# A change to a kernel

A Trainium2 kernel in raw Bass. Each change is traced through the code before it is run; then its result is given, and at the end why.

## The inputs

From the reference program:

~~~python
kernel_name = 'mk_perceiver_d4_seqx_r4_10b2f4'
~~~

The reference program's inputs, by name, type and shape:

~~~text
x: float32 [16, 64, 256]
ctx_512: float32 [16, 1024, 128]
L0_xattn_Wq: float32 [256, 1024]
L0_xattn_Wk: float32 [128, 1024]
L0_xattn_Wv: float32 [128, 1024]
L0_xattn_Wo: float32 [1024, 256]
L0_xattn_bo: float32 [256]
L0_attn_W: float32 [256, 512]
L0_ffn_W_fc: float32 [1024, 256]
L0_ffn_b_fc: float32 [1024]
L0_ffn_A_fc: float32 [16, 256]
L0_ffn_B_fc: float32 [1024, 16]
L0_ffn_W_proj: float32 [256, 1024]
L0_ffn_b_proj: float32 [256]
L0_ffn_A_proj: float32 [16, 1024]
L0_ffn_B_proj: float32 [256, 16]
L1_xattn_ln1_g: float32 [256]
L1_xattn_ln1_b: float32 [256]
L1_xattn_ln2_g: float32 [256]
L1_xattn_ln2_b: float32 [256]
L1_xattn_a1_wq: float32 [16, 256, 32]
L1_xattn_a1_wk: float32 [16, 256, 32]
L1_xattn_a1_wv: float32 [16, 256, 32]
L1_xattn_a1_li1_w: float32 [512, 256]
L1_xattn_a1_li1_b: float32 [256]
L1_xattn_a1_lnx_g: float32 [256]
L1_xattn_a1_lnx_b: float32 [256]
L1_xattn_a1_lny_g: float32 [256]
L1_xattn_a1_lny_b: float32 [256]
L1_xattn_a1_ln3_g: float32 [256]
L1_xattn_a1_ln3_b: float32 [256]
L1_xattn_a1_li2_w: float32 [256, 1024]
L1_xattn_a1_li2_b: float32 [1024]
L1_xattn_a1_li3_w: float32 [1024, 256]
L1_xattn_a1_li3_b: float32 [256]
L1_xattn_a2_wq: float32 [16, 256, 32]
L1_xattn_a2_wk: float32 [16, 128, 32]
L1_xattn_a2_wv: float32 [16, 128, 32]
L1_xattn_a2_li1_w: float32 [512, 256]
L1_xattn_a2_li1_b: float32 [256]
L1_xattn_a2_lnx_g: float32 [256]
L1_xattn_a2_lnx_b: float32 [256]
L1_xattn_a2_lny_g: float32 [128]
L1_xattn_a2_lny_b: float32 [128]
L1_xattn_a2_ln3_g: float32 [256]
L1_xattn_a2_ln3_b: float32 [256]
L1_xattn_a2_li2_w: float32 [256, 1024]
L1_xattn_a2_li2_b: float32 [1024]
L1_xattn_a2_li3_w: float32 [1024, 256]
L1_xattn_a2_li3_b: float32 [256]
L1_attn_q_w: float32 [256, 256]
L1_attn_k_w: float32 [256, 256]
L1_attn_v_w: float32 [256, 256]
L1_attn_out_w: float32 [256, 256]
L1_attn_out_b: float32 [256]
L1_ffn_router_w: float32 [256, 8]
L1_ffn_router_b: float32 [8]
L1_ffn_w1: float32 [8, 256, 1024]
L1_ffn_b1: float32 [8, 1024]
L1_ffn_w2: float32 [8, 1024, 256]
L1_ffn_b2: float32 [8, 256]
L2_xattn_ln1_g: float32 [256]
L2_xattn_ln1_b: float32 [256]
L2_xattn_ln2_g: float32 [256]
L2_xattn_ln2_b: float32 [256]
L2_xattn_a1_wq: float32 [16, 256, 32]
L2_xattn_a1_wk: float32 [16, 256, 32]
L2_xattn_a1_wv: float32 [16, 256, 32]
L2_xattn_a1_li1_w: float32 [512, 256]
L2_xattn_a1_li1_b: float32 [256]
L2_xattn_a1_lnx_g: float32 [256]
L2_xattn_a1_lnx_b: float32 [256]
L2_xattn_a1_lny_g: float32 [256]
L2_xattn_a1_lny_b: float32 [256]
L2_xattn_a1_ln3_g: float32 [256]
L2_xattn_a1_ln3_b: float32 [256]
L2_xattn_a1_li2_w: float32 [256, 1024]
L2_xattn_a1_li2_b: float32 [1024]
L2_xattn_a1_li3_w: float32 [1024, 256]
L2_xattn_a1_li3_b: float32 [256]
L2_xattn_a2_wq: float32 [16, 256, 32]
L2_xattn_a2_wk: float32 [16, 128, 32]
L2_xattn_a2_wv: float32 [16, 128, 32]
L2_xattn_a2_li1_w: float32 [512, 256]
L2_xattn_a2_li1_b: float32 [256]
L2_xattn_a2_lnx_g: float32 [256]
L2_xattn_a2_lnx_b: float32 [256]
L2_xattn_a2_lny_g: float32 [128]
L2_xattn_a2_lny_b: float32 [128]
L2_xattn_a2_ln3_g: float32 [256]
L2_xattn_a2_ln3_b: float32 [256]
L2_xattn_a2_li2_w: float32 [256, 1024]
L2_xattn_a2_li2_b: float32 [1024]
L2_xattn_a2_li3_w: float32 [1024, 256]
L2_xattn_a2_li3_b: float32 [256]
L2_attn_key: float32 [512, 2, 256]
L2_attn_value: float32 [512, 2, 256]
L2_attn_mag_q: float32 []
L2_attn_dir_q: float32 [256, 256]
L2_attn_A_q: float32 [8, 256]
L2_attn_B_q: float32 [256, 8]
L2_attn_bias_q: float32 [256]
L2_attn_mag_v: float32 []
L2_attn_dir_v: float32 [256, 256]
L2_attn_A_v: float32 [8, 256]
L2_attn_B_v: float32 [256, 8]
L2_attn_bias_v: float32 [256]
L2_attn_k_w: float32 [256, 256]
L2_attn_k_b: float32 [256]
L2_attn_out_w: float32 [256, 256]
L2_attn_out_b: float32 [256]
L2_ffn_gate_w: float32 [8, 256]
L2_ffn_w_gate: float32 [8, 128, 256]
L2_ffn_w_up: float32 [8, 128, 256]
L2_ffn_w_down: float32 [8, 256, 128]
L3_xattn_Wq: float32 [256, 256]
L3_xattn_bq: float32 [256]
L3_xattn_Wk: float32 [128, 256]
L3_xattn_bk: float32 [256]
L3_xattn_Wv: float32 [128, 256]
L3_xattn_bv: float32 [256]
L3_xattn_Wo: float32 [256, 256]
L3_xattn_bo: float32 [256]
L3_attn_mask: bool [512, 512]
L3_attn_Wq: float32 [256, 256]
L3_attn_bq: float32 [256]
L3_attn_Wk: float32 [256, 256]
L3_attn_bk: float32 [256]
L3_attn_Wv: float32 [256, 256]
L3_attn_bv: float32 [256]
L3_attn_Wo: float32 [256, 256]
L3_attn_bo: float32 [256]
L3_ffn_clip_x: float32 [1]
L3_ffn_clip_down: float32 [1]
L3_ffn_w_gate: float32 [704, 256]
L3_ffn_w_up: float32 [704, 256]
L3_ffn_w_down: float32 [256, 704]
~~~

## The kernel

This version passes the check below. Parts that the changes do not touch are left out, as marked.

~~~python
from contextlib import ExitStack, contextmanager
import numpy as np
import concourse.bass as bass
from concourse import mybir
F32 = mybir.dt.float32
F32R = mybir.dt.float32r
I32 = mybir.dt.int32
BF16 = mybir.dt.bfloat16
ALU = mybir.AluOpType
ACT = mybir.ActivationFunctionType
AX = mybir.AxisListType
RMAX = bass.bass_isa.ReduceOp.max
RADD = bass.bass_isa.ReduceOp.add
P = 128
B, S, D = 16, 64, 256
TOK = B * S
NT = TOK // P
KD = D // P
H = 16
CTX, CD = 1024, 128
KT = CTX // P
BANK = 512
HALVES = TOK // BANK
# ... lines 24 to 26 left out
UPPER_BITS = -(1 << 12)
MAGIC = 1.5 * 2.0 ** 23
E1, F1 = 8, 1024
# ... lines 30 to 34 left out
def constants():
# ... lines 36 to 47 left out
    at, cols = {}, 0
    for name, a in parts.items():
        at[name] = (cols, a.shape[1])
# ... lines 51 to 57 left out
    def __init__(self, eng, done, turn=0, steps=0):
        self.eng, self.done, self.base, self.n = eng, done, turn * steps, 0
# ... lines 60 to 65 left out
def stage(c, name, *signals, loads=()):
    nc = c.nc
    c.stages += 1
    sems = [c.spare.pop() if c.spare else nc.alloc_semaphore(f"signal_{c.stages}_{s}")
            for s in signals + ("landed",) * bool(loads)]
    with nc.Block(f"s{c.stages}_{name}") as block:
        if loads:
            landed = sems[-1]
            @block.sync
            def _(sp):
                for dst, src in loads:
                    sp.dma_start(dst, src).then_inc(landed, 16)
                sp.wait_ge(landed, 16 * len(loads))
# ... lines 79 to 83 left out
def wait(eng, signal, value):
    if not (isinstance(value, int) and value <= 0):
        eng.wait_ge(signal, value)
def turns(eng, n, body):
    body(0)
    with eng.Fori(1, n) as i:
        body(i)
# ... lines 91 to 95 left out
        last = nc.vector.bn_stats(c.stats[:, t, :], src[:, t, :])
# ... lines 97 to 99 left out
        last = nc.vector.bn_aggr(c.moments[:, t, :], c.stats[:, t, :])
# ... lines 101 to 106 left out
def norm_rows(c, name, src, dst, gamma=None, beta=None, loads=()):
# ... lines 108 to 111 left out
        def _(act):
            root(c, act, NT, varied, rooted, 0)
# ... lines 114 to 128 left out
            def _(pool):
                for t in range(1, NT, 2):
                    pool.wait_ge(gained, t + 1)
                    nc.gpsimd.tensor_tensor(dst[:, t, :], dst[:, t, :], beta, ALU.add)
def norm_T(c, name, src, outs, regroup=False, loads=()):
# ... lines 134 to 137 left out
        def _(dve):
            moments(c, dve, InOrder(dve, vector_done), src, NT, varied, rooted, 0)
            for t in range(NT):
                nc.vector.tensor_scalar(c.normed[:, t, :], src[:, t, :], c.moments[:, t, 0:1],
                                        c.rstd[:, t:t + 1], ALU.subtract, ALU.mult).then_inc(normed, 1)
        @block.tensor
        def _(pe):
            for t in range(NT):
                pe.wait_ge(normed, t + 1)
                for k in range(KD):
                    last = nc.tensor.transpose(c.ps[:, t, k * P:(k + 1) * P],
                                               c.normed[:, t, k * P:(k + 1) * P], c.ident)
                last.then_inc(turned, 1)
# ... lines 151 to 168 left out
def project_T(c, name, projections, loads=()):
    nc = c.nc
    with stage(c, name, "summed", "drained", loads=loads) as (block, summed, drained):
# ... lines 172 to 186 left out
        def _(act):
            at = 0
            for w, kc, srcT, n, dst, func, bias in projections:
                for m in range(n):
                    for half in range(HALVES):
# ... lines 192 to 196 left out
                        else:
                            nc.scalar.activation(out, c.ps[:, at % 8, :], func,
                                                 bias=bias[:, m:m + 1]).then_inc(drained, 1)
                        at += 1
def project_rows(c, name, srcT, kc, w, n, dst, base=None, bias=None):
    nc = c.nc
    with stage(c, name, "summed", "added") as (block, summed, added):
        @block.tensor
        def _(pe):
            for t in range(NT):
                for k in range(kc):
                    last = nc.tensor.matmul(c.ps[:, t, 0:n], srcT[:, k, t * P:(t + 1) * P], w[:, k, 0:n], start=(k == 0), stop=(k == kc - 1))
                last.then_inc(summed, 1)
        @block.vector
        def _(dve):
            done = 0
            for t in range(NT):
# ... lines 214 to 218 left out
                first = base[:, t, 0:n] if base is not None else bias[:, 0:n]
# ... lines 220 to 229 left out
        def _(pe):
            for t in range(NT):
                for k in range(KD):
                    last = nc.tensor.transpose(c.ps[:, t, k * P:(k + 1) * P], srcT[:, k, t * P:(t + 1) * P], c.ident)
                last.then_inc(turned, 1)
        @block.vector
        def _(dve):
            for t in range(NT):
                dve.wait_ge(turned, t + 1)
                nc.vector.tensor_tensor(dst[:, t, :], c.ps[:, t, 0:D], base[:, t, :], ALU.add)
# ... lines 240 to 243 left out
        def _(dve):
            nc.vector.tensor_tensor(dst[:], a[:], b[:], ALU.add)
GROUPS = 4
PER = H // GROUPS
def token_attention(c, name, dh, qT, kT, v, oT, heads, apart=None, after=None, linear=None, regrouped=False):
# ... lines 249 to 259 left out
    ps = c.ps.rearrange("p n (h k) -> p n h k", h=PER)
# ... lines 261 to 263 left out
    with stage(c, name, "q_owned", "scored", "maxed", "expd", "weighed", "turned", "kept", "summed", "totalled", "inverted",
# ... lines 265 to 275 left out
        def _(pool):
            def own(i):
                wait(pool, scored, GROUPS * i)
                for ch in range(nch):
                    last = nc.gpsimd.tensor_tensor(
                        q_own[:, ch * hpc:(ch + 1) * hpc, :],
                        qT[:, ch, bass.ts(i, P)].unsqueeze(1).to_broadcast([P, hpc, P]),
                        heads.unsqueeze(2).to_broadcast([P, hpc, P]), ALU.mult)
                last.then_inc(q_owned, 1)
            turns(pool, NT, own)
# ... lines 286 to 366 left out
        def _(act):
            def weigh(i, g):
# ... lines 369 to 373 left out
                for h in range(g * PER, (g + 1) * PER):
                    last = nc.scalar.activation(plain[:, h, :], ps[:, g, h % PER, :], ACT.Exp,
                                                bias=negmax[:, h:h + 1], accum_out=total[:, h:h + 1])
# ... lines 377 to 393 left out
            def first(i):
# ... lines 395 to 401 left out
        def _(dve):
            for h in range(H):
                nc.vector.tensor_scalar(dst[:, h, :], wkT[:, h // hpc, :], heads[:, h % hpc:h % hpc + 1], None, ALU.mult)
# ... lines 405 to 433 left out
        def _(dve):
            for h in range(H):
                nc.vector.tensor_scalar(qp[:, :, h, :], qT[:, h // hpc, :].rearrange("p (b q) -> p b q", q=S),
                                        heads[:, h % hpc:h % hpc + 1], None, ALU.mult)
TILES = 8
STEPS = 2 * TILES
def context_attention(c, name, qp, ctxT, rows, gamma=None, beta=None, wk=None, bk=None):
# ... lines 441 to 456 left out
    PIECES, PIECE_AT = 4, 2
# ... lines 458 to 462 left out
    with stage(c, name, "landed0", "landed1", "keys_made", "keysummed", "scaled_keys", "q_masked", "keys_masked", "q_ready", "keys_ready", "scored", "maxed", "weighed", "turned_lo",
# ... lines 464 to 466 left out
        landed = (landed0, landed1)
        def all_turns(eng, body):
            body(0, True, False)
            with eng.Fori(1, B // 2 - 1) as j:
                body(j, False, False)
            body(B // 2 - 1, False, True)
        @block.sync
        def _(sp):
            def turn(j, first, last):
                for a in range(2):
                    if not first:
                        sp.wait_ge(summed, TILES * (2 * j + a - 1))
                    sp.dma_start(keysT[:, a, :], ctxT[2 * j + a]).then_inc(landed[a], 16)
                    sp.dma_start(values[:, a, :, :], rows[2 * j + a]).then_inc(landed[a], 16)
            all_turns(sp, turn)
        @block.gpsimd
        def _(pool):
            def lower(src, upper, dst, ready):
                nc.gpsimd.tensor_tensor(dst, src, upper, ALU.subtract).then_inc(ready, 1)
            def turn(j, first, last):
# ... lines 487 to 506 left out
        def _(pe):
# ... lines 508 to 515 left out
            def scores(j, n):
                a = n // TILES % 2
                if n % TILES == 0:
                    pe.wait_ge(q_masked, 4 * j + 2 * (n // TILES) + 2)
                    pe.wait_ge(q_ready, 2 * j + n // TILES + 1)
                    pieces = PIECES if direct else 1
# ... lines 522 to 525 left out
                for q, keys in ((0, (0, 1)), (1, (0,))):
                    for half in range(CTX // BANK):
                        cols = slice(half * BANK, (half + 1) * BANK)
# ... lines 529 to 533 left out
            def turn_probs(j, n, last):
# ... lines 535 to 537 left out
                for bank, ts, kept, turned in ((0, LO, kept_lo, turned_lo), (1, HI, kept_hi, turned_hi)):
                    wait(pe, kept, STEPS * j + n)
                    for t in range(ts.start, ts.stop):
                        put = nc.tensor.transpose(turnPS[:, bank, (t % 4) * P:(t % 4 + 1) * P],
# ... lines 542 to 557 left out
            def turn(j, first, last):
                if first:
                    for m in range(PIECES * direct):
                        wait(pe, keys_made, m - 1)
                        key_piece(j, 0, m, m % 2)
                    wait(pe, keys_made, PIECES * direct)
                    scores(j, 0)
                for n in range(STEPS):
# ... lines 566 to 572 left out
                    if direct and 0 <= n % TILES - PIECE_AT < PIECES and not (last and n >= TILES):
                        pe.wait_ge(kept_lo, STEPS * j + n + 1)
# ... lines 575 to 581 left out
        def _(dve):
            def upper(src, masked, dst, signal, before):
                nc.vector.tensor_scalar(masked.bitcast(I32), src.bitcast(I32), UPPER_BITS, None,
                                        ALU.bitwise_and).then_inc(signal, 1)
                dve.wait_ge(signal, 2 * before + 1)
                nc.vector.tensor_copy(dst, masked).then_inc(signal, 1)
            def mask_queries(j, n):
                b = 2 * j + n // TILES
                wait(dve, q_ready, b)
                if direct:
                    wait(dve, keys_ready, PIECES * b)
                    wait(dve, keys_masked, 2 * PIECES * b)
                upper(qflat[:, b, :], q_upper, q_cut[:, n // TILES % 2, 0, :], q_masked, b)
            def mask_keys(j, n):
# ... lines 596 to 599 left out
                else:
                    dve.wait_ge(landed[a], 32 * (j + n // STEPS) + 32)
                wait(dve, keys_ready, b)
# ... lines 603 to 615 left out
            def row_max(j, n):
                dve.wait_ge(scored, STEPS * j + n + 1)
                wait(dve, weighed, STEPS * j + n - 1)
                nc.vector.tensor_reduce(small[:, 0, n % 2:n % 2 + 1], scorePS[:, n % 2, :], AX.X, ALU.max,
                                        negate=True).then_inc(maxed, 1)
            def keep_lo(j, n):
                dve.wait_ge(turned_lo, STEPS * j + n + 1)
                wait(dve, summed, STEPS * j + n - 1)
                nc.vector.tensor_copy(probsT[:, n % 2, LO, :],
                                      turnPS[:, 0, :].rearrange("p (t m) -> p t m", t=4)).then_inc(kept_lo, 1)
            def scale(j, n):
                dve.wait_ge(weighed, STEPS * j + n + 1)
                nc.vector.reciprocal(small[:, 2, n % 2:n % 2 + 1], small[:, 1, n % 4:n % 4 + 1]).then_inc(inverted, 1)
                dve.wait_ge(inverted, STEPS * j + n + 1)
                dve.wait_ge(summed, STEPS * j + n + 1)
                wait(dve, flipped, STEPS * j + n - 1)
                nc.vector.tensor_scalar(outn[:, n % 2, :], sumPS[:, 0:P],
                                        small[:, 2, n % 2:n % 2 + 1], None, ALU.mult).then_inc(scaled, 1)
            def turn(j, first, last):
# ... lines 635 to 660 left out
        def _(act):
            def make_keys(j, n, m, bank):
                at = PIECES * (2 * j + n // TILES) + m
                act.wait_ge(keysummed, at + 1)
                wait(act, keys_ready, at - 1)
                nc.scalar.activation(made[:, m % 2, :], turnPS[:, bank, :], ACT.Identity,
                                     bias=bk[:, m // 2:m // 2 + 1]).then_inc(keys_made, 1)
            def weigh(j, n):
                act.wait_ge(maxed, STEPS * j + n + 1)
                wait(act, turned_hi, STEPS * j + n - 1)
                wait(act, inverted, STEPS * j + n - 3)
                nc.scalar.activation(probs[:, n % 2, :], scorePS[:, n % 2, :], ACT.Exp,
                                     bias=small[:, 0, n % 2:n % 2 + 1],
                                     accum_out=small[:, 1, n % 4:n % 4 + 1]).then_inc(weighed, 1)
            def keep_hi(j, n):
                act.wait_ge(turned_hi, STEPS * j + n + 1)
                wait(act, summed, STEPS * j + n - 1)
                nc.scalar.activation(probsT[:, n % 2, HI, :], turnPS[:, 1, :].rearrange("p (t m) -> p t m", t=4),
                                     ACT.Copy).then_inc(kept_hi, 1)
            def store(j, n):
                act.wait_ge(flipped, STEPS * j + n + 1)
                a, r = n // TILES, n % TILES
                out = qflat[:, 2 * j + a, r * P:(r + 1) * P]
                src = flipPS[:, 0:P]
                if affine:
                    nc.scalar.activation(out, src, ACT.Identity, scale=gamma, bias=beta).then_inc(stored, 1)
                else:
                    nc.scalar.activation(out, src, ACT.Copy).then_inc(stored, 1)
            def turn(j, first, last):
                if first:
                    for m in range(PIECES * direct):
                        make_keys(j, 0, m, m % 2)
# ... lines 693 to 702 stand in the diff
                    store(j, STEPS - 2)
                    store(j, STEPS - 1)
            all_turns(act, turn)
def head_values(c, name, wv, nch, hpc, dh, qp, oT, bias=None):
    nc = c.nc
    own = c.work[:, 0:H * P].rearrange("p (h m) -> p h m", h=H)
    nb = BANK // S
    with stage(c, name, "zeroed", "owned", "summed", "drained") as (block, zeroed, owned, summed, drained):
        @block.vector
        def _(dve):
            nc.vector.memset(c.work[:, 0:H * P], 0.0).then_inc(zeroed, 1)
            dve.wait_ge(zeroed, 1)
            for h in range(H):
                at = (h % hpc) * dh
                nc.vector.tensor_copy(own[:, h, at:at + dh], wv[:, h * dh:(h + 1) * dh]).then_inc(owned, 1)
        @block.tensor
        def _(pe):
            at = 0
            for ch in range(nch):
                pe.wait_ge(owned, (ch + 1) * hpc)
                for half in range(HALVES):
# ... lines 724 to 733 left out
        def _(act):
            at = 0
            for ch in range(nch):
                for half in range(HALVES):
# ... lines 738 to 741 left out
                    else:
                        nc.scalar.activation(out, c.ps[:, at % 8, :], ACT.Identity,
                                             bias=bias[:, ch:ch + 1]).then_inc(drained, 1)
                    at += 1
def norm_context(c, rows, rows_n, keysT_n, loads=()):
# ... lines 747 to 749 left out
    raw = w[:, 0:4096].rearrange("p (a t d) -> p a t d", a=2, t=T2)
# ... lines 751 to 753 left out
    with stage(c, "norm_context", "landed0", "landed1", "vector_done", "varied", "rooted", "normed", "turned", "kept",
# ... lines 755 to 757 left out
        landed, rows_out, keys_out = (landed0, landed1), (rows_out0, rows_out1), (keys_out0, keys_out1)
        TURNS = B // 4
        @block.sync
        def _(sp):
            def turn(j):
                for a in range(2):
                    wait(sp, normed, 2 * j + a - 1)
                    sp.dma_start(raw[:, a, :, :].rearrange("p (b t) d -> p b t d", b=2),
                                 rows[bass.ds(2 * (2 * j + a), 2)].rearrange("b p t d -> p b t d")).then_inc(landed[a], 16)
            turns(sp, TURNS, turn)
        @block.vector
        def _(dve):
            def turn(j):
                for a in range(2):
                    dve.wait_ge(landed[a], 16 * j + 16)
# ... lines 773 to 775 left out
                    wait(dve, rows_out[a], 16 * j)
                    wait(dve, turned, 2 * j + a - 1)
# ... lines 778 to 784 left out
        def _(pe):
            def turn(j):
                for a in range(2):
                    pe.wait_ge(normed, 2 * j + a + 1)
                    wait(pe, kept, 2 * j + a - 1)
                    for t in range(T2):
                        last = nc.tensor.transpose(c.ps[:, 4 * a + t // 4, (t % 4) * P:(t % 4 + 1) * P],
                                                   unit[:, a, t, :], c.ident)
                    last.then_inc(turned, 1)
            turns(pe, TURNS, turn)
        @block.scalar
        def _(act):
            def turn(j):
                for a in range(2):
# ... lines 799 to 803 left out
                    wait(act, keys_out[a], 16 * j)
# ... lines 805 to 813 left out
def gated_scan(c, hg, outT):
    nc = c.nc
    hidden, gate = hg[:, 0:2, :], hg[:, 2:4, :]
# ... lines 817 to 821 left out
    with stage(c, "gated_scan", "gates_ready", "vector_done") as (block, gates_ready, vector_done):
        @block.scalar
        def _(act):
            nc.scalar.activation(sig_h, hidden, ACT.Sigmoid).then_inc(gates_ready, 1)
            nc.scalar.activation(take, gate, ACT.Sigmoid).then_inc(gates_ready, 1)
            nc.scalar.activation(keep, gate, ACT.Sigmoid, scale=-1.0).then_inc(gates_ready, 1)
# ... lines 828 to 838 left out
def fake_quant_lora(c, name, w, flat, kc, n, a_rows, b_T):
# ... lines 840 to 844 left out
    with stage(c, name, "vector_done", "maxed", "shared", "summed") as (block, vector_done, maxed, shared, summed):
        @block.tensor
        def _(pe):
            for k in range(kc):
                for m in range(per):
                    nc.tensor.matmul(c.ps[:, (k * per + m) % 8, 0:width], a_rows[:, k * P:(k + 1) * P],
                                     b_T[:, m * width:(m + 1) * width], start=True, stop=True).then_inc(summed, 1)
        @block.gpsimd
        def _(pool):
            pool.wait_ge(maxed, 1)
            nc.gpsimd.partition_all_reduce(c.scal[:, 1:2], c.scal[:, 0:1], P, RMAX).then_inc(shared, 1)
        @block.vector
        def _(dve):
            chain = InOrder(dve, vector_done)
            nc.vector.tensor_reduce(c.scal[:, 0:1], flat, AX.X, ALU.max, apply_absolute_value=True).then_inc(maxed, 1)
# ... lines 860 to 868 left out
            for k in range(kc):
                for m in range(per):
                    part = w[:, k, m * width:(m + 1) * width]
                    nc.vector.scalar_tensor_tensor(out=part, in0=c.ps[:, (k * per + m) % 8, 0:width], scalar=2.0,
                                                   in1=part, op0=ALU.mult, op1=ALU.add)
def dora(c, name, vT, a_rows, b_T, mag):
    nc = c.nc
    flat = vT.rearrange("p k n -> p (k n)")
    with stage(c, name, "summed", "vector_done", "squared", "added", "shared") as (
            block, summed, vector_done, squared, added, shared):
        @block.tensor
        def _(pe):
            for k in range(KD):
                nc.tensor.matmul(c.ps[:, k, 0:D], a_rows[:, k * P:(k + 1) * P], b_T, start=True, stop=True).then_inc(summed, 1)
        @block.gpsimd
        def _(pool):
            pool.wait_ge(squared, 1)
            nc.gpsimd.partition_all_reduce(c.scal[:, 5:6], c.scal[:, 0:1], P, RADD).then_inc(added, 1)
        @block.scalar
        def _(act):
            act.wait_ge(added, 1)
            nc.scalar.activation(c.scal[:, 2:3], c.scal[:, 5:6], ACT.Sqrt).then_inc(shared, 1)
        @block.vector
        def _(dve):
            chain = InOrder(dve, vector_done)
            dve.wait_ge(summed, KD)
            chain(nc.vector.tensor_tensor(vT, vT, c.ps[:, 0:KD, 0:D], ALU.add))
            chain(nc.vector.tensor_tensor(c.work[:, 0:KD * D], flat, flat, ALU.mult))
            nc.vector.tensor_reduce(c.scal[:, 0:1], c.work[:, 0:KD * D], AX.X, ALU.add).then_inc(squared, 1)
# ... lines 898 to 902 left out
def route(c, name, logits, gates, gatesT, top, soft):
# ... lines 904 to 912 left out
    with stage(c, name, "vector_done", "shifted", "weighed", "gated", "turned") as (
            block, vector_done, shifted, weighed, gated, turned):
        @block.vector
        def _(dve):
            chain = InOrder(dve, vector_done)
            chain(nc.vector.tensor_reduce(one, logits, AX.X, ALU.max))
            if soft:
                nc.vector.tensor_tensor(prob, logits, wide(one), ALU.subtract).then_inc(shifted, 1)
# ... lines 921 to 940 left out
            if soft:
# ... lines 942 to 945 left out
                nc.vector.tensor_tensor(gates, prob, wide(two), ALU.mult).then_inc(gated, 1)
            else:
                dve.wait_ge(weighed, 1)
                nc.vector.scalar_tensor_tensor(out=gates, in0=rank, scalar=float(top), in1=wide(two),
                                               op0=ALU.is_lt, op1=ALU.mult).then_inc(gated, 1)
            for half in range(HALVES):
                dve.wait_ge(turned, half + 1)
                nc.vector.tensor_copy(gatesT[:, half * BANK:(half + 1) * BANK], c.ps[0:E, half, :])
        @block.scalar
        def _(act):
            act.wait_ge(shifted, 1)
            if soft:
                nc.scalar.activation(prob, prob, ACT.Exp).then_inc(weighed, 1)
            else:
                nc.scalar.activation(two, two, ACT.Sigmoid).then_inc(weighed, 1)
        @block.tensor
        def _(pe):
            pe.wait_ge(gated, 1)
            for half in range(HALVES):
                for t in range(4):
                    last = nc.tensor.transpose(c.ps[0:E, half, t * P:(t + 1) * P], gates[:, 4 * half + t, :], c.ident)
                last.then_inc(turned, 1)
# ... lines 968 to 1035 stand in the diff
    pick = w[0:E2, 0:E2 * P].rearrange("p (e m) -> p e m", e=E2)
    mine = w[:, 1024:5120].rearrange("p (a k t) -> p a k t", a=2, k=KD)
    silu = w[:, 5120:7168].rearrange("p (a t) -> p a t", a=2)
    hidden = w[:, 7168:9216].rearrange("p (a t) -> p a t", a=2)
    with stage(c, "glu_experts", "picks", "spread", "scaled", "raised", "silued", "mixed", "lowered", "added") as (
            block, picks, spread, scaled, raised, silued, mixed, lowered, added):
        @block.tensor
        def _(pe):
            pe.wait_ge(picks, 1)
            for e in range(E2):
                a = e % 2
                for half in range(HALVES):
                    pe.wait_ge(scaled, 2 * e)
                    nc.tensor.matmul(c.ps[:, half, :], pick[:, e, :], gatesT[:, half * BANK:(half + 1) * BANK],
                                     start=True, stop=True).then_inc(spread, 1)
                for half in range(HALVES):
                    cols = slice(half * BANK, (half + 1) * BANK)
                    pe.wait_ge(scaled, 2 * e + half + 1)
                    pe.wait_ge(mixed, 2 * (e - 1) + half + 1 if e else 0)
                    for bank, wt in ((2, gate_w), (4, up_w)):
                        for k in range(KD):
                            last = nc.tensor.matmul(c.ps[:, bank + half, :], wt[:, e, k, :], mine[:, a, k, cols],
                                                    start=(k == 0), stop=(k == KD - 1))
                    last.then_inc(raised, 1)
                for t in range(NT):
                    pe.wait_ge(mixed, 2 * e + t // 4 + 1)
                    n = NT * e + t
                    if n >= 2:
                        pe.wait_ge(added, n - 1)
                    nc.tensor.matmul(c.ps[:, 6 + t % 2, 0:D], hidden[:, a, t * P:(t + 1) * P], down_w[:, e, :],
                                     start=True, stop=True).then_inc(lowered, 1)
        @block.scalar
        def _(act):
            for e in range(E2):
                for half in range(HALVES):
                    act.wait_ge(raised, 2 * e + half + 1)
                    if e >= 2:
                        act.wait_ge(mixed, 2 * (e - 2) + half + 1)
                    nc.scalar.activation(silu[:, e % 2, half * BANK:(half + 1) * BANK], c.ps[:, 2 + half, :],
                                         ACT.Silu).then_inc(silued, 1)
        @block.vector
        def _(dve):
            nc.vector.tensor_copy(pick, c.ident[0:E2, 0:E2].unsqueeze(2).to_broadcast([E2, E2, P])).then_inc(picks, 1)
            for e in range(E2):
                a = e % 2
                for half in range(HALVES):
                    cols = slice(half * BANK, (half + 1) * BANK)
                    dve.wait_ge(spread, 2 * e + half + 1)
                    if e >= 2:
                        dve.wait_ge(raised, 2 * (e - 2) + half + 1)
# ... lines 1086 to 1088 left out
                for half in range(HALVES):
                    cols = slice(half * BANK, (half + 1) * BANK)
                    dve.wait_ge(silued, 2 * e + half + 1)
                    if e >= 2:
                        dve.wait_ge(lowered, NT * (e - 2) + 4 * half + 4)
                    nc.vector.tensor_tensor(hidden[:, a, cols], silu[:, a, cols], c.ps[:, 4 + half, :],
                                            ALU.mult).then_inc(mixed, 1)
                for t in range(NT):
                    dve.wait_ge(lowered, NT * e + t + 1)
                    if e:
                        dve.wait_ge(added, NT * (e - 1) + t + 1)
                    nc.vector.tensor_tensor(x[:, t, :], x[:, t, :], c.ps[:, 6 + t % 2, 0:D], ALU.add).then_inc(added, 1)
def elu_plus_one(c, name, t):
    nc = c.nc
    e = c.work[:, 0:2048].rearrange("p (n t) -> p n t", n=2)
    with stage(c, name, "clipped", "raised") as (block, clipped, raised):
        @block.vector
        def _(dve):
            nc.vector.tensor_scalar(e, t, 0.0, None, ALU.min).then_inc(clipped, 1)
            dve.wait_ge(raised, 1)
            nc.vector.scalar_tensor_tensor(out=t, in0=t, scalar=1.0, in1=e, op0=ALU.add, op1=ALU.max)
        @block.scalar
        def _(act):
            act.wait_ge(clipped, 1)
            nc.scalar.activation(e, e, ACT.Exp).then_inc(raised, 1)
# ... lines 1114 to 1128 left out
def turn_bf16(c, name, turns):
    nc = c.nc
    ps = c.ps.bitcast(BF16)
    with stage(c, name, "turned", "kept") as (block, turned, kept):
        @block.tensor
        def _(pe):
            for n, (src, dst) in enumerate(turns):
                if n >= 8:
                    pe.wait_ge(kept, n - 7)
                rows, cols = src.shape
                nc.tensor.transpose(ps[0:cols, n % 8, 0:rows], src, c.ident16[0:rows, 0:rows]).then_inc(turned, 1)
        @block.vector
        def _(dve):
            for n, (src, dst) in enumerate(turns):
                dve.wait_ge(turned, n + 1)
                rows, cols = src.shape
                nc.vector.tensor_copy(dst, ps[0:cols, n % 8, 0:rows]).then_inc(kept, 1)
# ... lines 1146 to 1149 left out
        def _(act):
            nc.scalar.activation(c.scal[:, 4:5], clip, ACT.Sigmoid).then_inc(clip_ready, 1)
        @block.gpsimd
        def _(pool):
            pool.wait_ge(maxed, 1)
            nc.gpsimd.partition_all_reduce(c.scal[:, 1:2], c.scal[:, 0:1], P, RMAX).then_inc(shared, 1)
# ... lines 1156 to 1186 left out
        def _(act):
            act.wait_ge(scales, 2)
            for at in range(NJ3 * HALVES):
                j = at // HALVES
                act.wait_ge(raised, at + 1)
                if at >= 2:
                    act.wait_ge(mixed, at - 1)
                nc.scalar.activation(g[:, at % 2, :], c.ps[0:J3, 2 * (at % 4), :], ACT.Silu,
                                     scale=sg[:, j:j + 1]).then_inc(silued, 1)
# ... lines 1196 to 1210 left out
        def _(dve):
            nc.vector.tensor_scalar(sd, sd, sh, None, ALU.mult).then_inc(scales, 1)
        @block.tensor
        def _(pe):
            for at in range(KD * HALVES):
                m, half = at // HALVES, at % HALVES
                for j in range(NJ3):
                    last = nc.tensor.matmul(c.ps[:, at, :], wdT[:, j, m * P:(m + 1) * P],
                                            hq[:, j, half * BANK:(half + 1) * BANK],
                                            start=(j == 0), stop=(j == NJ3 - 1))
                last.then_inc(summed, 1)
        @block.scalar
        def _(act):
            act.wait_ge(scales, 1)
            for at in range(KD * HALVES):
                m, half = at // HALVES, at % HALVES
                act.wait_ge(summed, at + 1)
                nc.scalar.activation(outT[:, m, half * BANK:(half + 1) * BANK], c.ps[:, at, :], ACT.Copy,
                                     scale=sd[:, m:m + 1])
def region(buf, at, shape, parts=P):
    n = int(np.prod(shape))
    v = buf[0:parts, at:at + n]
    if len(shape) == 2:
        v = v.rearrange("p (a b) -> p a b", a=shape[0])
    elif len(shape) == 3:
        v = v.rearrange("p (a b c) -> p a b c", a=shape[0], b=shape[1])
    return v, at + n
class Places:
    def __init__(self, c, d, at=0):
        self.c, self.d, self.at, self.vec, self.loads = c, d, at, 0, []
# ... lines 1241 to 1246 left out
        v, self.at = region(self.c.weights, self.at, (k, n))
        self.loads.append((v, chunks(self.d[name])))
        return v
    def cols(self, name, n):
# ... lines 1251 to 1258 left out
        v, self.at = region(self.c.weights, self.at, (n,), parts)
# ... lines 1260 to 1286 left out
def ffn_L0(c, d):
    p = Places(c, d)
    w1, w2 = p.mat("L0_ffn_W_fcT", 2, 1024), p.mat("L0_ffn_W_projT", 8, 256)
# ... lines 1290 to 1296 left out
    hidden = region(c.big, 0, (8, TOK))[0]
    project_T(c, "up", [(w1, 2, c.xT, 8, hidden, ACT.Gelu, b1)])
    project_rows(c, "down", hidden, 8, w2, 256, c.x, c.x, b2)
def mha_tail(c, li2, b2, li3, b3, g3, be3, loads=()):
    norm_T(c, "norm3", c.r, [(c.xT, g3, be3)])
    hidden = region(c.big, 0, (8, TOK))[0]
    project_T(c, "up", [(li2, 2, c.xT, 8, hidden, ACT.Gelu, b2)], loads=loads)
    project_rows(c, "down", hidden, 8, li3, 256, c.r, c.r, b3)
def block_mha(c, d, L):
# ... lines 1306 to 1342 left out
    qp = region(c.big, 0, (B, H, S))[0]
# ... lines 1344 to 1350 left out
def attn_L1(c, d):
    p = Places(c, d)
    wq, wk, wv, wo = (p.mat(f"L1_attn_{s}", 2, 256) for s in ("q_wT", "k_wT", "v_wT", "out_wT"))
    bo = p.row("L1_attn_out_b", 256)
    norm_T(c, "norm", c.x, [(c.xT, None, None)], loads=p.take())
    qT, kT = region(c.big, 0, (2, TOK))[0], region(c.big, 2048, (2, TOK))[0]
    v, oT = region(c.big, 4096, (NT, 256))[0], region(c.big, 8192, (2, TOK))[0]
    project_T(c, "queries_keys", [(wq, 2, c.xT, 2, qT, ACT.Identity, None), (wk, 2, c.xT, 2, kT, ACT.Identity, None)])
    project_rows(c, "values", c.xT, 2, wv, 256, v)
    token_attention(c, "self", 16, qT, kT, v, oT, c.mask["heads16"], apart=(P // S, c.members64, c.others64))
    project_rows(c, "output", oT, 2, wo, 256, c.x, c.x, bo)
def ffn_L1(c, d):
    p = Places(c, d)
# ... lines 1364 to 1371 stand in the diff
    project_rows(c, "gated_bias", gatesT.unsqueeze(1), 1, b2.unsqueeze(1), 256, c.x, c.x)
    relu_experts(c, c.xT, gates, d["L1_ffn_w1"], d["L1_ffn_b1"], d["L1_ffn_w2"], c.x)
def attn_L2(c, d):
    p = Places(c, d)
    vq, vv, wk, wo = (p.mat(f"L2_attn_{s}", 2, 256) for s in ("dir_qT", "dir_vT", "k_wT", "out_wT"))
    aq, bqT, av, bvT = (p.few(f"L2_attn_{s}", 8, 256) for s in ("A_q", "B_qT", "A_v", "B_vT"))
    mq, mv = p.row("L2_attn_mag_q", 1), p.row("L2_attn_mag_v", 1)
    bq, bk = p.cols("L2_attn_bias_q", 2), p.cols("L2_attn_k_b", 2)
    bv, bo = p.row("L2_attn_bias_v", 256), p.row("L2_attn_out_b", 256)
    norm_T(c, "norm", c.x, [(c.xT, None, None)], regroup=True, loads=p.take())
    dora(c, "dora_q", vq, aq, bqT, mq)
    dora(c, "dora_v", vv, av, bvT, mv)
    qT, kT = region(c.big, 0, (2, TOK))[0], region(c.big, 2048, (2, TOK))[0]
    v, oT = region(c.big, 4096, (NT, 256))[0], region(c.big, 8192, (2, TOK))[0]
    project_T(c, "queries_keys", [(vq, 2, c.xT, 2, qT, ACT.Identity, bq), (wk, 2, c.xT, 2, kT, ACT.Identity, bk)])
    project_rows(c, "values", c.xT, 2, vv, 256, v, None, bv)
    token_attention(c, "self", 16, qT, kT, v, oT, c.mask["heads16"], apart=(P // B, c.members16, c.others16),
                    regrouped=True)
    project_rows(c, "output", oT, 2, wo, 256, c.x, c.x, bo)
def ffn_L2(c, d):
    p = Places(c, d)
    gw = p.mat("L2_ffn_gate_wT", 2, 8)
    wg, at = region(c.weights, 16, (E2, KD, I2))
    wu, at = region(c.weights, at, (E2, KD, I2))
    wd, at = region(c.weights, at, (E2, D))
    p.loads += [(wg, d["L2_ffn_w_gateT"]), (wu, d["L2_ffn_w_upT"]), (wd, d["L2_ffn_w_downT"])]
    norm_T(c, "norm", c.x, [(c.xT, None, None)], loads=p.take())
    logits, at = region(c.mid, 0, (NT, E2))
    gates, at = region(c.mid, at, (NT, E2))
    gatesT, at = region(c.mid, at, (TOK,), E2)
# ... lines 1402 to 1430 left out
def ffn_L3(c, d):
    p = Places(c, d)
    wg, at = region(c.weights, 0, (NJ3, D), J3)
    wu, at = region(c.weights, at, (NJ3, D), J3)
    wd, at = region(c.weights, at, (KD, I3))
# ... lines 1436 to 1442 left out
    half = c.mid.bitcast(BF16)
# ... lines 1444 to 1451 left out
    w2 = wide[:, 0:KD * I3].rearrange("p (j n) -> p j n", j=KD)
    quant_rows(c, "quant_gate", wg, J3, NJ3, D, sg, w8, gq)
    quant_rows(c, "quant_up", wu, J3, NJ3, D, su, w8, uq)
    quant_rows(c, "quant_down", wd, P, KD, I3, sd, w2, dq)
    turn_bf16(c, "turn_weights",
              [(q[:, j, k * P:(k + 1) * P], t[:, k, j * J3:(j + 1) * J3])
               for q, t in ((gq, gT), (uq, uT)) for j in range(NJ3) for k in range(KD)]
              + [(dq[:, k, j * J3:(j + 1) * J3], dT[:, j, k * P:(k + 1) * P]) for j in range(NJ3) for k in range(KD)])
    quant_activations(c, "quant_x", c.xT, P, KD, clip_x, sx, xq)
    hidden = region(c.big, 0, (NJ3, TOK), J3)[0]
    quant_glu_up(c, xq, gT, uT, sg, su, sx, hidden)
    hq = c.big.bitcast(BF16)[0:J3, 16384:16384 + NJ3 * TOK].rearrange("p (j t) -> p j t", j=NJ3)
    quant_activations(c, "quant_h", hidden, J3, NJ3, clip_h, sh, hq)
    quant_glu_down(c, hq, dT, sd, sh, c.xT)
    add_turned(c, "add", c.xT, c.x, c.x)
SUBLAYERS = [cross_L0, scan_L0, ffn_L0, lambda c, d: block_mha(c, d, "L1"), attn_L1, ffn_L1,
             lambda c, d: block_mha(c, d, "L2"), attn_L2, ffn_L2, cross_L3, attn_L3, ffn_L3]
def perceiver(nc, d, out, const_at, first=0, last=12):
    with ExitStack() as ctx:
        def sb(name, n, dt=F32):
            return ctx.enter_context(nc.sbuf_tensor(name, [P, n], dt))[:, :]
        c = Core(nc)
        c.ps = ctx.enter_context(nc.psum_tensor("ps", [P, 8, BANK], F32))[:, :, :]
# ... lines 1475 to 1485 stand in the diff
        c.vecs = sb("vecs", 2 * VECS)
        c.vecs2 = sb("vecs2", 16)
        kept_cols = const_at["members64"][0]
        const = sb("const", kept_cols)
        casts = c.work[:, 0:d["const"].shape[1] - kept_cols]
        c.mask = {k: const[:, a:a + n] if a < kept_cols else casts[:, a - kept_cols:a - kept_cols + n]
                  for k, (a, n) in const_at.items()}
        c.ident = c.mask["ident"]
        c.ident16 = sb("ident16", P, BF16)
        c.members64, c.others64, c.members16, c.others16 = (
            sb(n, P, BF16) for n in ("members64", "others64", "members16", "others16"))
# ... lines 1497 to 1511 left out
            def _(dve):
                nc.vector.tensor_copy(c.ident16, c.ident)
                for size, members, others in ((S, c.members64, c.others64), (B, c.members16, c.others16)):
                    nc.vector.tensor_copy(members, c.mask[f"members{size}"])
                    nc.vector.tensor_copy(others, c.mask[f"others{size}"])
                nc.vector.memset(c.eps, EPS_LN)
# ... lines 1518 to 1521 left out
        with stage(c, "store", "stored") as (block, stored):
            @block.sync
            def _(sp):
                sp.dma_start(out.rearrange("(t p) d -> p t d", p=P), c.x).then_inc(stored, 16)
                sp.wait_ge(stored, 16)
def lay_out(i):
    a = {k: np.asarray(v) for k, v in i.items()}
    o = {}
    def cols(name):
# ... lines 1531 to 1604 left out
~~~

## The check

Each version is built for the chip and then run in the instruction-level simulator with its race detector on. The run must end, and the outputs must be finite and agree with the reference within bounds. A version can fail by a data race, a semaphore race, a deadlock, NaN or inf, wrong values, a read of memory that it has not written, or a refusal by the build. The simulator fills memory that was never written with NaN and refuses most reads of bytes that still belong to an earlier tile.

## Change 1, to the kernel above

~~~diff
--- before.py
+++ after.py
@@ -693,10 +693,10 @@
                     weigh(j, 0)
                 for n in range(STEPS):
                     keep_hi(j, n)
+                    if not (last and n == STEPS - 1):
+                        weigh(j, n + 1)
                     if direct and 0 <= n % TILES - PIECE_AT < PIECES and not (last and n >= TILES):
                         make_keys(j, n // TILES * TILES + TILES, n % TILES - PIECE_AT, 0)
-                    if not (last and n == STEPS - 1):
-                        weigh(j, n + 1)
                     if not (first and n < 2):
                         store(j, n - 2)
                 if last:
@@ -968,68 +968,183 @@
 def relu_experts(c, xT, gates, w1, b1, w2, x):
     nc = c.nc
     NF = F1 // P
-    up = [c.weights[:, 4096 * a:4096 * a + 2048].rearrange("p (k n) -> p k n", k=KD) for a in range(2)]
-    down = [c.weights[:, 4096 * a + 2048:4096 * a + 4096].rearrange("p (k n) -> p k n", k=NF) for a in range(2)]
+    W = KD * F1
+    UNITS = 2 * HALVES
+    TILES_U = NT // HALVES
+    raw = [[c.weights[:, (2 * a + part) * W:(2 * a + part + 1) * W] for part in range(2)] for a in range(2)]
     bias = [c.vecs2[:, NF * a:NF * a + NF] for a in range(2)]
-    hidden = [c.big[:, 8192 * a:8192 * a + 8192].rearrange("p (n t) -> p n t", n=NF) for a in range(2)]
-    UPS = NF * HALVES
-    with stage(c, "relu_experts", "landed0", "landed1", "raised", "active", "lowered", "added") as (
-            block, landed0, landed1, raised, active, lowered, added):
+    w_cut = c.cut_wide[:, 0:8 * W].rearrange("p (a w x n) -> p a w x n", a=2, w=2, x=2)
+    x_cut = c.cut_wide[:, 8 * W:8 * W + 2 * KD * TOK].rearrange("p (x k t) -> p x k t", x=2, k=KD)
+    up = w_cut[:, :, 0, :, :].rearrange("p a x (k n) -> p a x k n", k=KD)
+    down = w_cut[:, :, 1, :, :].rearrange("p a x (k n) -> p a x k n", k=NF)
+    hidden = c.cut_big.rearrange("p (u x n t) -> p u x n t", u=2, x=2, n=NF)
+    flat = xT.rearrange("p k t -> p (k t)")
+    pieces = flat[:, 0:2 * BANK].rearrange("p (a t) -> p a t", a=2)
+    masked = flat[:, 2 * BANK:3 * BANK]
+    masked_w = flat[:, 3 * BANK:4 * BANK]
+    x_masked = c.big[:, 0:KD * TOK]
+    CUTS_W = 2 * W // BANK
+    with stage(c, "relu_experts", "landed0", "landed1", "x_upper", "x_lower", "w_masked", "w_upper", "w_lower", "raised",
+               "active", "masked", "upper", "lower", "lowered", "added") as (
+            block, landed0, landed1, x_upper, x_lower, w_masking, w_upper, w_lower, raised, active, masking, upper,
+            lower, lowered, added):
         landed = (landed0, landed1)
+        def all_turns(eng, body):
+            body(0, True, False)
+            with eng.Fori(1, E1 // 2 - 1) as j:
+                body(j, False, False)
+            body(E1 // 2 - 1, False, True)
+        def w_piece(a, i):
+            return i * BANK // W, slice(i * BANK % W, i * BANK % W + BANK)
         @block.sync
         def _(sp):
-            def turn(j):
+            def turn(j, first, last):
                 for a in range(2):
-                    wait(sp, lowered, NT * (2 * j + a - 1))
-                    sp.dma_start(up[a], w1[2 * j + a].rearrange("(k p) n -> p k n", p=P)).then_inc(landed[a], 16)
-                    sp.dma_start(down[a], w2[2 * j + a].rearrange("(k p) n -> p k n", p=P)).then_inc(landed[a], 16)
+                    wait(sp, w_lower, CUTS_W * (2 * j + a - 1))
+                    wait(sp, w_upper, CUTS_W * (2 * j + a - 1))
+                    wait(sp, active, HALVES * NF * (2 * j + a - 1))
+                    sp.dma_start(raw[a][0].rearrange("p (k n) -> p k n", k=KD),
+                                 w1[2 * j + a].rearrange("(k p) n -> p k n", p=P)).then_inc(landed[a], 16)
+                    sp.dma_start(raw[a][1].rearrange("p (k n) -> p k n", k=NF),
+                                 w2[2 * j + a].rearrange("(k p) n -> p k n", p=P)).then_inc(landed[a], 16)
                     sp.dma_start(bias[a], b1[2 * j + a]).then_inc(landed[a], 16)
-            turns(sp, E1 // 2, turn)
+            all_turns(sp, turn)
         @block.tensor
         def _(pe):
-            def turn(j):
-                for a in range(2):
-                    pe.wait_ge(landed[a], 48 * j + 48)
-                    for at in range(UPS):
-                        m, half = at // HALVES, at % HALVES
-                        if at >= 8:
-                            pe.wait_ge(active, UPS * (2 * j + a) + at - 7)
-                        else:
-                            wait(pe, added, NT * (2 * j + a - 1) + at + 1)
+            def raise_unit(j, u):
+                a, half, e = u // HALVES % 2, u % HALVES, 2 * j + u // HALVES
+                cols = slice(half * BANK, (half + 1) * BANK)
+                if half == 0:
+                    pe.wait_ge(w_upper, CUTS_W * (e + 1))
+                    pe.wait_ge(w_lower, CUTS_W * (e + 1))
+                for m in range(NF):
+                    at = NF * (HALVES * e + half) + m
+                    wait(pe, active, at - 3)
+                    for wx, xs in ((0, (0, 1)), (1, (0,))):
                         for k in range(KD):
-                            last = nc.tensor.matmul(c.ps[:, at % 8, :], up[a][:, k, m * P:(m + 1) * P],
-                                                    xT[:, k, half * BANK:(half + 1) * BANK],
-                                                    start=(k == 0), stop=(k == KD - 1))
-                        last.then_inc(raised, 1)
-                    for t in range(NT):
-                        if t == 0:
-                            pe.wait_ge(active, UPS * (2 * j + a) + UPS)
+                            for xx in xs:
+                                put = nc.tensor.matmul(c.ps[:, m % 4, :], up[:, a, wx, k, m * P:(m + 1) * P],
+                                                       x_cut[:, xx, k, cols], start=(wx == 0 and k == 0 and xx == 0),
+                                                       stop=(wx == 1 and k == KD - 1))
+                    put.then_inc(raised, 1)
+            def lower_unit(j, u):
+                a, half, e = u // HALVES % 2, u % HALVES, 2 * j + u // HALVES
+                pe.wait_ge(upper, NF * (HALVES * e + half + 1))
+                pe.wait_ge(lower, NF * (HALVES * e + half + 1))
+                for t in range(TILES_U):
+                    wait(pe, added, TILES_U * (HALVES * e + half - 1) + t + 1)
+                    for hx, ws in ((0, (0, 1)), (1, (0,))):
                         for f in range(NF):
-                            last = nc.tensor.matmul(c.ps[:, t, 0:D], hidden[a][:, f, t * P:(t + 1) * P], down[a][:, f, :],
-                                                    start=(f == 0), stop=(f == NF - 1))
-                        last.then_inc(lowered, 1)
-            turns(pe, E1 // 2, turn)
+                            for wx in ws:
+                                put = nc.tensor.matmul(c.ps[:, 4 + t, 0:D], hidden[:, half, hx, f, t * P:(t + 1) * P],
+                                                       down[:, a, wx, f, :], start=(hx == 0 and f == 0 and wx == 0),
+                                                       stop=(hx == 1 and f == NF - 1))
+                    put.then_inc(lowered, 1)
+            def turn(j, first, last):
+                if first:
+                    pe.wait_ge(x_upper, 2)
+                    pe.wait_ge(x_lower, 1)
+                    raise_unit(j, 0)
+                for u in range(UNITS):
+                    if not (last and u == UNITS - 1):
+                        raise_unit(j, u + 1)
+                    lower_unit(j, u)
+            all_turns(pe, turn)
         @block.scalar
         def _(act):
-            def turn(j):
-                for a in range(2):
-                    for at in range(UPS):
-                        m, half = at // HALVES, at % HALVES
-                        act.wait_ge(raised, UPS * (2 * j + a) + at + 1)
-                        nc.scalar.activation(hidden[a][:, m, half * BANK:(half + 1) * BANK], c.ps[:, at % 8, :],
-                                             ACT.Relu, bias=bias[a][:, m:m + 1]).then_inc(active, 1)
-            turns(act, E1 // 2, turn)
-        @block.vector
-        def _(dve):
-            def turn(j):
-                for a in range(2):
-                    for t in range(NT):
-                        dve.wait_ge(lowered, NT * (2 * j + a) + t + 1)
-                        wait(dve, added, NT * (2 * j + a - 1) + t + 1)
-                        nc.vector.scalar_tensor_tensor(out=x[:, t, :], in0=c.ps[:, t, 0:D],
-                                                       scalar=gates[:, t, bass.ds(2 * j + a, 1)], in1=x[:, t, :],
-                                                       op0=ALU.mult, op1=ALU.add).then_inc(added, 1)
-            turns(dve, E1 // 2, turn)
+            def relus(j, u):
+                a, half, e = u // HALVES % 2, u % HALVES, 2 * j + u // HALVES
+                for m in range(NF):
+                    at = NF * (HALVES * e + half) + m
+                    act.wait_ge(raised, at + 1)
+                    wait(act, masking, at - 1)
+                    wait(act, lower, at - 1)
+                    nc.scalar.activation(pieces[:, m % 2, :], c.ps[:, m % 4, :], ACT.Relu,
+                                         bias=bias[a][:, m:m + 1]).then_inc(active, 1)
+            def turn(j, first, last):
+                if first:
+                    act.wait_ge(x_upper, 2)
+                    act.wait_ge(x_lower, 1)
+                for u in range(UNITS):
+                    relus(j, u)
+            all_turns(act, turn)
+        @block.vector
+        def _(dve):
+            def mask(src, dst, signal):
+                nc.vector.tensor_scalar(dst.bitcast(I32), src.bitcast(I32), UPPER_BITS, None,
+                                        ALU.bitwise_and).then_inc(signal, 1)
+            def cut_weights(j, a, i):
+                e, p = 2 * j + a, a % 2
+                part, cols = w_piece(p, i)
+                if i == 0:
+                    dve.wait_ge(landed[p], 48 * (j + a // 2) + 48)
+                wait(dve, w_upper, CUTS_W * e + i)
+                mask(raw[p][part][:, cols], masked_w, w_masking)
+                dve.wait_ge(w_masking, CUTS_W * e + i + 1)
+                nc.vector.tensor_copy(w_cut[:, p, part, 0, cols], masked_w).then_inc(w_upper, 1)
+            def cut_hidden(j, u, m):
+                half, e = u % HALVES, 2 * j + u // HALVES
+                at = NF * (HALVES * e + half) + m
+                dve.wait_ge(active, at + 1)
+                wait(dve, upper, at)
+                mask(pieces[:, m % 2, :], masked, masking)
+                dve.wait_ge(masking, at + 1)
+                wait(dve, lowered, TILES_U * (HALVES * e + half - 1))
+                nc.vector.tensor_copy(hidden[:, half, 0, m, :], masked).then_inc(upper, 1)
+            def add(j, u, t):
+                half, e = u % HALVES, 2 * j + u // HALVES
+                at = TILES_U * (HALVES * e + half) + t
+                dve.wait_ge(lowered, at + 1)
+                wait(dve, added, at - NT + 1)
+                tile = half * TILES_U + t
+                nc.vector.scalar_tensor_tensor(out=x[:, tile, :], in0=c.ps[:, 4 + t, 0:D],
+                                               scalar=gates[:, tile, bass.ds(2 * j + u // HALVES, 1)],
+                                               in1=x[:, tile, :], op0=ALU.mult, op1=ALU.add).then_inc(added, 1)
+            def turn(j, first, last):
+                if first:
+                    mask(flat, x_masked, x_upper)
+                    dve.wait_ge(x_upper, 1)
+                    nc.vector.tensor_copy(x_cut[:, 0, :, :].rearrange("p k t -> p (k t)"), x_masked).then_inc(x_upper, 1)
+                    dve.wait_ge(x_upper, 2)
+                    dve.wait_ge(x_lower, 1)
+                    for i in range(CUTS_W):
+                        cut_weights(j, 0, i)
+                for u in range(UNITS):
+                    for m in range(NF):
+                        cut_hidden(j, u, m)
+                        if m % 2 and not (last and u >= HALVES):
+                            cut_weights(j, u // HALVES + 1, (u % HALVES) * (CUTS_W // 2) + m // 2)
+                        if m % 2 == 0 and not (first and u == 0):
+                            add(j, u - 1, m // 2)
+                if last:
+                    for t in range(TILES_U):
+                        add(j, UNITS - 1, t)
+            all_turns(dve, turn)
+        @block.gpsimd
+        def _(pool):
+            def turn(j, first, last):
+                def cut_weights(a, i):
+                    e, p = 2 * j + a, a % 2
+                    part, cols = w_piece(p, i)
+                    pool.wait_ge(w_upper, CUTS_W * e + i + 1)
+                    nc.gpsimd.tensor_tensor(w_cut[:, p, part, 1, cols], raw[p][part][:, cols],
+                                            w_cut[:, p, part, 0, cols].bitcast(F32), ALU.subtract).then_inc(w_lower, 1)
+                if first:
+                    pool.wait_ge(x_upper, 1)
+                    nc.gpsimd.tensor_tensor(x_cut[:, 1, :, :].rearrange("p k t -> p (k t)"), flat, x_masked,
+                                            ALU.subtract).then_inc(x_lower, 1)
+                    for i in range(CUTS_W):
+                        cut_weights(0, i)
+                for u in range(UNITS):
+                    half, e = u % HALVES, 2 * j + u // HALVES
+                    for m in range(NF):
+                        pool.wait_ge(upper, NF * (HALVES * e + half) + m + 1)
+                        nc.gpsimd.tensor_tensor(hidden[:, half, 1, m, :], pieces[:, m % 2, :],
+                                                hidden[:, half, 0, m, :].bitcast(F32),
+                                                ALU.subtract).then_inc(lower, 1)
+                        if m % 2 and not (last and u >= HALVES):
+                            cut_weights(u // HALVES + 1, (u % HALVES) * (CUTS_W // 2) + m // 2)
+            all_turns(pool, turn)
 def glu_experts(c, xT, gatesT, gate_w, up_w, down_w, x):
     nc = c.nc
     w = c.work
@@ -1364,8 +1479,8 @@
     rw, rb = p.mat("L1_ffn_router_w", 2, 8), p.row("L1_ffn_router_b", 8)
     b2 = p.few("L1_ffn_b2", E1, 256)
     norm_T(c, "norm", c.x, [(c.xT, None, None)], loads=p.take())
+    gates = region(c.weights, 8200, (NT, E1))[0]
     logits, at = region(c.mid, 0, (NT, E1))
-    gates, at = region(c.mid, at, (NT, E1))
     gatesT, at = region(c.mid, at, (TOK,), E1)
     project_rows(c, "router", c.xT, 2, rw, 8, logits, None, rb)
     route(c, "route", logits, gates, gatesT, 2, True)
@@ -1475,11 +1590,14 @@
         tiles = lambda v: v.rearrange("p (t d) -> p t d", t=NT)
         c.x = tiles(sb("x", NT * D))
         c.xT = sb("xT", KD * TOK).rearrange("p (k t) -> p k t", k=KD)
+        big_at = -(-nc.sbuf_base // 32) * 32
         c.big = sb("big", B * H * S)
         work_at = -(-nc.sbuf_base // 32) * 32
         c.work = sb("work", 12288)
         c.mid = sb("mid", 8 * TOK)
         c.r, c.base = tiles(c.mid[:, 4 * TOK:6 * TOK]), tiles(c.mid[:, 6 * TOK:8 * TOK])
+        c.cut_wide = nc.alloc_sbuf_tensor_at("cut_wide", [P, 12288 + 8 * TOK], F32R, offset=work_at)[:, :]
+        c.cut_big = nc.alloc_sbuf_tensor_at("cut_big", [P, B * H * S], F32R, offset=big_at)[:, :]
         c.cut = nc.alloc_sbuf_tensor_at("cut", [P, 4096 + 8 * TOK], F32R, offset=work_at + 4 * 8192)[:, :]
         c.normed = tiles(c.work[:, 0:NT * D])
         c.weights = sb("weights", 8400)
~~~

### Trace

**Step 1. Hunks in order.**
- Hunk 1, `context_attention` scalar turn: `weigh(j, n + 1)` moves ahead of `make_keys(...)`. It touches probs, scorePS, turnPS bank 0, and semaphores maxed, weighed and keys_made.
- Hunk 2, `relu_experts`: rewritten with weights, x and hidden split into upper and lower F32R parts. It uses PSUM banks 0-3 (raise) and 4-7 (lower), eight masked or cut signals, and a new Pool block.
- Hunk 3, `ffn_L1`: `gates` moves from c.mid to c.weights column 8200.
- Hunk 4, `perceiver`: `cut_wide` is aliased over work and mid, `cut_big` over big.

**Step 2. Hunk 1.** Does the earlier weigh create a cycle? weigh(n+1) waits `maxed >= STEPS*j+n+2`, hence scored n+2. The pieces are made at n%8 = 2..5. The scores that need a whole new key set start at n%8 = 0, so the weigh that depends on them is weigh(8), called at n = 7, after every make_keys. The PE lines ordering scores against key_piece are left out (566-572 and 575-581). The printed lines show no cycle, and the set of instructions on the queue is unchanged.

**Step 3. Aliases and sizes.** W = 2048. `w_cut` takes 8W = 16384 columns and `x_cut` 2·2·1024 = 4096, for a total of 20480 = 12288 + 8·1024, exactly the size of `cut_wide`. `hidden` takes 2·2·8·512 = 16384 = B·H·S, which fits `cut_big`. work is 49152 bytes, a multiple of 32, so mid follows it, as the older `cut` also assumes. No new SBUF space is claimed by the aliases.

**Step 4. gates.** `raw` uses weights columns 0 to 8191, and gates uses 8200..8263 of 8400. In mid, gates would have been overwritten by w_cut (mid 0..4095), so the move is needed. gatesT in mid is consumed by `gated_bias`, a stage before relu_experts. This place is sound.

**Step 5. x split.** `mask(flat, x_masked, x_upper)` writes big 0..2047. The copy follows after x_upper 1, and Pool subtracts after x_upper 1. DVE waits `x_lower, 1` before anything reuses xT (masked_w) or hidden, and ACT waits x_upper 2 and x_lower 1 before writing `pieces`. All reads of xT are therefore closed before it becomes scratch. Pool touches SBUF only, which the GPSIMD rules require.

**Step 6. Weight reuse.** Expert e overwrites the w_cut slot of e-2. The part 0 cuts (i = 0..3) run in unit u%2 = 0, after a cut_hidden that waited for active of the following expert, so the raises of the old one are finished. The Trainium skill's TensorE page says matmuls complete in program order. The part 1 cuts run one unit later, after four adds have waited for lowered of the old expert's last unit. Pool's lower write follows w_upper. Sync waits 8·(e-1) on both cut counts and 16·(e-1) on active, so raw and bias are free. `landed` is waited as 48·(index)+48, with later DMAs issued only after that wait has passed. The orders hold.

**Step 7. PSUM.** raise into bank m%4 waits `active, at - 3`, so relu at-4 has been drained. lower into bank 4+t waits added of the previous unit's tile t. No two engines meet in a bank.

**Step 8. First unit, U = 0, by hand.** PE raises at = 0..3 freely; at = 4 needs active 1, and at = 7 needs active 4. ACT: relu 0 and 1 run freely, relu 2 needs masking 1 and lower 1, relu 3 needs masking 2 and lower 2. DVE runs cut_hidden 0, 1, 2, ... and, because `not (first and u == 0)` is false, performs no add. The odd m also cut expert 1's weights, which have landed. Everything drains: active 8, upper 8, lower 8.

**Step 9. Second unit, U = 1.** The PE turn is: `raise_unit(j, 0)`, then for u = 0 `raise_unit(j, u + 1)` and only after that `lower_unit(j, u)`. So lower_unit(0) sits behind the entire raise_unit(1), at = 8..15.

DVE at u = 1, m = 0: cut_hidden at = 8 raises masking to 9 and upper to 9. Its wait on lowered is 4·(1-1) = 0, which is skipped. Then `if m % 2 == 0 and not (first and u == 0): add(j, u - 1, m // 2)` calls add(0, 0), which does `dve.wait_ge(lowered, at + 1)` with at = 0, so lowered ≥ 1.

Can PE reach that increment while DVE stands there?
- raise at = 15 waits `active, at - 3` = 12.
- active 12 is relu at = 11, which waits `masking, at - 1` = 10 and lower ≥ 10.
- masking 10 is cut_hidden at = 9, DVE's m = 1 iteration, which comes after add(0, 0).

Values at the standstill: masking 9, upper 9, lower 9. Relu 8, 9 and 10 pass (10 needs 9), so active = 11. PE issues at = 12 (needs 9), 13 (10) and 14 (11), then stops at 15 wanting 12. lowered is 0.

The ring is therefore: DVE waits lowered 1, PE waits active 12, ACT waits masking 10, and that increment lies behind DVE's own wait.

**Step 10. Is there any escape?** Each engine's queue is in order, and a wait holds everything behind it. Nothing else increments lowered, active or masking, and no expression changes with timing. Pool waits for upper 10, which is also behind DVE. The two-slot `pieces` plus four raise banks let six tiles past the first cut, at = 8 to 14 being raised, while eight are needed.

**Step 11. Correction to the count.** With one cut done, seven raises (8..14) are reached, not six; one short of eight. The finding stands, since at = 15 is required before lower_unit(0).

**Step 12. Remaining places.** add's order over x, and gates read with `bass.ds`, look regular. The three-product start/stop flags cover one group each: start on the first matmul, stop at the last k or f of the final term.

**Step 13. Weighing.** No race or illegal operand appears in the printed lines. The circular wait in relu_experts occurs on every schedule, in the first turn at unit 1. The forecast is that the run stops there with DVE, PE, ACT and Pool all waiting.

Verdict before the run: it deadlocks (chance of passing: 3 in 100).

### Result

The version deadlocked.

~~~text
DeadlockException: Deadlock detected!
simulate(): machine quiescent with 30 timeline(s) still parked — deadlock:
  core 0 I-11792: parked on SemWait { wait: SyncWait { sync_type: semaphore, id: 113, ant_name: Some("signal_4_varied"), wait_mode: sem_ge_imm, wait_value: Some(12), wait_reg: None }, receive_overhead_ns: 29 }
  core 0 I-13779: parked on SemWait { wait: SyncWait { sync_type: semaphore, id: 114, ant_name: Some("signal_4_rooted"), wait_mode: sem_ge_imm, wait_value: Some(10), wait_reg: None }, receive_overhead_ns: 4 }
  core 0 I-14317: parked on SemWait { wait: SyncWait { sync_type: semaphore, id: 101, ant_name: Some("signal_2_unused"), wait_mode: sem_ge_imm, wait_value: Some(1), wait_reg: None }, receive_overhead_ns: 7 }
  core 0 I-15483: parked on SemWait { wait: SyncWait { sync_type: semaphore, id: 111, ant_name: Some("signal_3_keys_out0"), wait_mode: sem_ge_imm, wait_value: Some(10), wait_reg: None }, receive_overhead_ns: 35 }
[cut]
~~~

## Trying a fix

Step 9's ring. The printed waits, 12, 10, 1 and 10, match PE on `active`, ACT on `masking`, DVE on `lowered` and Pool on `upper`; names are recycled and the message is cut. The repair must let `cut_hidden` at 9 precede the first add: use odd `m`.

~~~diff
--- before.py
+++ after.py
@@ -1115,5 +1115,5 @@
                         if m % 2 and not (last and u >= HALVES):
                             cut_weights(j, u // HALVES + 1, (u % HALVES) * (CUTS_W // 2) + m // 2)
-                        if m % 2 == 0 and not (first and u == 0):
+                        if m % 2 and not (first and u == 0):
                             add(j, u - 1, m // 2)
                 if last:
~~~

With `cut_hidden` at 9 ahead of the add, `masking` and `lower` reach 10, `active` reaches 12, raise 15 issues and `lower_unit` 0 follows. Odd `m` still gives four adds per unit, before the next unit's part 1 cuts, so weight reuse holds. Every later unit repeats the pattern. Remaining risk: a fault hidden behind the stop, such as live data in `c.mid` under `cut_wide`, or accuracy of the split products. Chance of passing: 85 in 100.

The patched version passed the check.

The run confirms that the reordered add breaks the ring and shows no second fault in the simulator; the patched version was not run on a chip. The "must" in the try is too strong: by the code, issuing each `lower_unit(j, u)` before `raise_unit(j, u + 1)` would also break it, though that order was not run. The patch cures the fault and keeps the change, giving up the add's place after the even tiles. It leaves no spare tile.

## Why change 1 failed

The rule comes from the code: no increment of a ring can happen before its own wait passes. Before the change, DVE in `relu_experts` only added; ACT drained the raise banks without it, so a DVE waiting for `lowered` held up no raise that came before that lowering.

A chip would hang too: the waits cannot be met, which the hang page of the Trainium skill lists as a cause. This is not run on a chip.

The trace in hindsight. Step 9 decided it, and its numbers recount correctly. Step 10 is false in "let six tiles past the first cut": at = 8 to 14 is seven, as step 11 corrects. Step 2 rested in part on left-out PE lines; the patched version keeps that scalar order, so its pass settles that doubt for the simulator.

To carry over. When a pipelined rewrite gives one engine both the work that frees a producer's buffers and the work that waits for that producer's later output, count how many tiles the buffers let the producer finish while the engine stands at that wait, and compare that with how many the producer must finish before it issues the awaited work.
